# A change to a kernel

A Trainium2 kernel in raw Bass. Each change is traced through the code before it is run; then its result is given, and at the end why.

## The inputs

From the reference program:

~~~python
kernel_name = 'mk_prb_d2_jaxref_r8_5d6802'
~~~

The reference program's inputs, by name, type and shape:

~~~text
L0_attn_x: float32 [2, 512, 256]
L0_attn_rope_cache: float32 [512, 128]
L0_attn_position_ids: int32 [1, 512]
L0_attn_W_qkvz: float32 [256, 12288]
L0_attn_W_ba: float32 [256, 64]
L0_attn_conv_w: float32 [8192, 4]
L0_attn_dt_bias: float32 [32]
L0_attn_A_log: float32 [32]
L0_attn_norm_w: float32 [128]
L0_attn_W_out: float32 [4096, 256]
L0_ffn_w_gate_up: float32 [2048, 256]
L0_ffn_w_proj: float32 [256, 1024]
L1_attn_w_q: float32 [256, 256]
L1_attn_w_k: float32 [256, 64]
L1_attn_w_v: float32 [256, 64]
L1_attn_w_o: float32 [256, 256]
L1_attn_attn_norm_w: float32 [256]
L1_attn_moe_norm_w: float32 [256]
L1_attn_gate_w: float32 [256, 8]
L1_attn_w1: float32 [8, 256, 128]
L1_attn_w3: float32 [8, 256, 128]
L1_attn_w2: float32 [8, 128, 256]
L1_ffn_w1: float32 [1024, 256]
L1_ffn_b1: float32 [1024]
L1_ffn_w2: float32 [256, 1024]
L1_ffn_b2: float32 [256]
~~~

## The kernel

This version passes the check below. Parts that the changes do not touch are left out, as marked.

~~~python
from contextlib import ExitStack
import numpy as np
import concourse.bass as bass
from concourse import mybir
F32 = mybir.dt.float32
F32R = mybir.dt.float32r
BF16 = mybir.dt.bfloat16
I32 = mybir.dt.int32
ALU = mybir.AluOpType
ACT = mybir.ActivationFunctionType
AX = mybir.AxisListType.X
P = 128
B, T, D = 2, 512, 256
KD = D // P
HK, VR, DH = 16, 2, 128
C = 32
S = T // P
NT = B * S
BLK = (2 + VR) * DH
QKVZ = BLK + VR * DH
HC = VR * NT
W = HK * HC
# ... lines 23 to 26 left out
HEADS, KVH, HD = 16, 4, 16
REP = HEADS // KVH
SLOT = 32
TT = B * T // P
# ... lines 31 to 37 left out
        self.sem, self.per, self.unit = nc.alloc_semaphore(name, num=min(nc.free_semaphores)), per, unit
# ... lines 39 to 48 left out
class Chain:
    def __init__(self, engine, sig):
        self.engine, self.sig, self.n = engine, sig, 0
    def step(self, instruction):
        instruction.then_inc(self.sig.sem, 1)
        self.n += 1
        self.engine.wait_ge(self.sig.sem, self.n)
        return self.n - 1
def staged(nc, stage):
    return lambda n, shape, dt=F32: stage.enter_context(nc.sbuf_tensor(n, shape, dt))
# ... lines 59 to 61 left out
        at = next(stream, None)
# ... lines 63 to 68 left out
        at = next(stream, None)
        if at is not None:
            due.append((max(start + at, piece[0]), n, start, stream))
def build(nc, known, a, out):
    bank, pair = psum(nc)
    sb = lambda n, shape, dt=F32: nc.alloc_sbuf_tensor(n, shape, dt)
    dram = lambda n, shape: nc.dram_tensor(n, shape, F32, kind="Internal").ap()
    outer = ExitStack()
    m = {}
    m["yacc"] = sb("yacc", [P, NT, D])
    m["xT"] = sb("xT", [P, KD, NT, P])
# ... lines 80 to 86 stand in the diff
    with ExitStack() as stage:
        gdn(nc, a, c, pair, bank, staged(nc, stage), dram, m)
    sb = staged(nc, outer)
    m["xn"], m["gates"], m["aon"] = sb("l1_xn", [P, TT, D]), sb("gsc", [P, TT, EXPERTS]), sb("aon", [P, TT, D])
    m["l1w2T"] = sb("l1w2T", [P, 8, D], F32R)
    h1_at = nc.sbuf_base
    m["h1"] = sb("h1", [P, FF // P, B * T])
    m["h1_part"] = sb("h1_hi", [P, FF // P, B * T], F32R), nc.alloc_sbuf_tensor_at("h1_lo", [P, FF // P, B * T], F32R, offset=h1_at)
# ... lines 95 to 103 left out
        experts(nc, a, c, pair, bank, staged(nc, stage), m, out)
    return known
# ... lines 106 to 116 stand in the diff
    return c
def prep(s, a, c, bank, m, wide, more, small, ints, rows):
    xa, xT, tab, half = m["yacc"], m["xT"], m["tab"], c["half"]
    bn, mv, rs = m["stats"]
    part, col, *t = [ints[:, i * P:(i + 1) * P].bitcast(I32) for i in range(8)]
    wba, xn = small[:, 0:128].rearrange("p (k n) -> p k n", k=KD), wide.rearrange("p (n d) -> p n d", n=NT)
# ... lines 123 to 129 stand in the diff
    def on_sync(sp):
        yield START["x"]
# ... lines 132 to 142 stand in the diff
        pool.iota(part[:, :], pattern=[[0, P]], base=0, channel_multiplier=1).then_inc(s["iota"].sem, 1)
        pool.iota(col[:, :], pattern=[[1, P]], base=0, channel_multiplier=0).then_inc(s["iota"].sem, 1)
        yield START["prs"]
        pool.wait_ge(*s["pln"](2))
        pool.wait_ge(*s["const"]())
        pool.tensor_tensor(rs[:, 0:NT], rs[:, 0:NT], c["neghalf"][:, 0:NT], ALU.pow).then_inc(s["prs"].sem, 1)
    def on_vector(v):
        yield START["const"]
        v.wait_ge(*s["iota"]())
# ... lines 152 to 154 left out
        ch.step(v.tensor_copy(c["identb"][:, :], c["ident"][:, :]))
        ch.step(v.tensor_tensor(c["tri"][:, :], col[:, :], part[:, :], ALU.is_ge))
        ch.step(v.tensor_scalar(c["later"][:, :], c["tri"][:, :], 1.0, 1e30, ALU.subtract, ALU.mult))
# ... lines 158 to 171 left out
        v.wait_ge(*s["px"]())
        for i in range(NT):
            ins = v.bn_stats(bn[:, i, :], xa[:, i, :])
        ins.then_inc(s["pln"].sem, 1)
        v.wait_ge(*s["pln"](0))
        for i in range(NT):
            ins = v.bn_aggr(mv[:, i, :], bn[:, i, :])
        ins.then_inc(s["pln"].sem, 1)
        v.wait_ge(*s["pln"](1))
        v.tensor_scalar(rs[:, 0:NT], mv[:, :, 1], LN_EPS, None, ALU.add).then_inc(s["pln"].sem, 1)
        yield START["xn"]
        v.wait_ge(*s["prs"]())
        for i in range(NT):
            v.tensor_scalar(xn[:, i, :], xa[:, i, :], mv[:, i, 0:1], rs[:, i:i + 1], ALU.subtract, ALU.mult).then_inc(s["pln"].sem, 1)
        yield START["cwe"]
        v.wait_ge(*s["cwp"]())
        v.tensor_copy(m["cwall"][:, :, :], bank[3][:, 0:256].rearrange("p (j h) -> p h j", j=4)).then_inc(s["cwe"].sem, 1)
        yield START["ba"]
        gate = Chain(v, s["pgate"])
        v.wait_ge(*s["pba"]())
        v.wait_ge(*s["psmall"]())
# ... lines 193 to 195 left out
        v.wait_ge(*s["pact"](0))
        gate.step(v.tensor_scalar(tm[:, :], tm[:, :], 1.0, None, ALU.add))
        yield START["sp2"]
        v.wait_ge(*s["pact"](1))
        gate.step(v.scalar_tensor_tensor(sp_[:, :], ta[:, :], 0.0, sp_[:, :], ALU.max, ALU.add))
        gate.step(v.tensor_tensor(four(g), four(sp_), heads(alog), ALU.mult))
        gate.step(v.tensor_scalar(g[:, :], g[:, :], -1.0, None, ALU.mult))
        yield START["gc"]
# ... lines 204 to 217 stand in the diff
    def on_tensor(pe):
        yield START["xTp"]
        pe.wait_ge(*s["const"]())
        for n in range(NT + 2):
            if n >= 2:
                pe.wait_ge(*s["pxT"](n - 2))
            if n < NT:
                pe.wait_ge(*s["pln"](3 + n))
                for k in range(KD):
                    ins = pe.transpose(bank[n % 2][:, k * P:(k + 1) * P], xn[:, n, k * P:(k + 1) * P], c["ident"][:, :])
                ins.then_inc(s["pxTp"].sem, 1)
            if n == 2:
                pe.wait_ge(*s["pwba"]())
# ... lines 231 to 233 left out
        ins.then_inc(s["pba"].sem, 1)
        yield START["cwp"]
        pe.wait_ge(*s["pcw"]())
        pe.wait_ge(*s["const"]())
        for j in range(4):
            ins = pe.transpose(bank[3][:, j * 64:(j + 1) * 64], cwr[:, :, j], c["ident"][0:64, 0:64])
        ins.then_inc(s["cwp"].sem, 1)
        yield START["pgs"]
        pe.wait_ge(*s["pgate"](5))
        pe.wait_ge(*s["pact"](2))
        pe.matmul(bank[2][:, 0:W], c["tri"][:, :], g[:, :], start=True, stop=True)
        pe.matmul(bank[2][:, W:2 * W], c["ones"][:, :], g[:, :], start=True, stop=True).then_inc(s["pgsum"].sem, 1)
        yield START["pgT"]
        pe.wait_ge(*s["pgate"](6))
        for half_ in range(2):
            ins = pe.transpose(bank[3][:, half_ * P:(half_ + 1) * P], gc[:, half_ * P:(half_ + 1) * P], c["ident"][:, :])
        ins.then_inc(s["pgT"].sem, 1)
    def on_scalar(act):
        yield START["small"]
        act.dma_start(wba[:, :, :], a["L0_attn_W_ba"].rearrange("(k p) n -> p k n", p=P)).then_inc(s["pwba"].sem, 16)
        act.dma_start(cwr[:, :, :], a["L0_attn_conv_w"].rearrange("(h p) j -> h p j", p=P)).then_inc(s["pcw"].sem, 16)
        act.dma_start(dtb[:, :], a["L0_attn_dt_bias"].partition_broadcast(P)).then_inc(s["psmall"].sem, 16)
        act.dma_start(alog[:, :], a["L0_attn_A_log"].partition_broadcast(P)).then_inc(s["psmall"].sem, 16)
        act.dma_start(m["nw"][:, :], a["L0_attn_norm_w"].rearrange("(p o) -> p o", o=1)).then_inc(s["psmall"].sem, 16)
        yield START["xT"]
        for n in range(NT):
            act.wait_ge(*s["pxTp"](n))
            for k in range(KD):
                ins = act.copy(xT[:, k, n, :], bank[n % 2][:, k * P:(k + 1) * P])
            ins.then_inc(s["pxT"].sem, 1)
        yield START["asp"]
        act.wait_ge(*s["pgate"](1))
        act.wait_ge(*s["psmall"]())
        act.activation(alog[:, :], alog[:, :], ACT.Exp)
        act.activation(tm[:, :], tm[:, :], ACT.Exp, scale=-1.0).then_inc(s["pact"].sem, 1)
        yield START["asp2"]
        act.wait_ge(*s["pgate"](2))
        act.activation(sp_[:, :], tm[:, :], ACT.Ln).then_inc(s["pact"].sem, 1)
        yield START["abeta"]
        act.activation(tab[:, :, BETA, :, :], ba[:, :, 0:VR, :], ACT.Sigmoid).then_inc(s["pact"].sem, 1)
# ... lines 274 to 277 left out
        act.activation(tab[:, :, EL, :, :], bank[2][:, W:2 * W].rearrange("p (k h n) -> p k h n", k=HK, h=VR), ACT.Exp).then_inc(s["pact"].sem, 1)
    return {"sp": on_sync, "pool": on_gpsimd, "v": on_vector, "pe": on_tensor, "act": on_scalar}
# ... lines 280 to 283 left out
AT = {
# ... lines 285 to 309 left out
FINAL = {
# ... lines 311 to 320 left out
    "ogn": -264.95, "oTp": 1.55, "oT": 10.53, "wout0": 9.53, "wout1": -178.5, "y": 18.53, "RECUR": 95.11, "STEP": 8.31, "OUT": 20.41,
}
START = {
    "x": -358.07, "iota": -200.25, "small": -196.15, "const": -176.65, "q1in": 215.54, "q1out": 16.25, "fill": -63.99, "fill2": 35.07, "q0r": -108.49, "q0p": -40.98, "tb": -319.89,
    "px": -477.92, "prs": -636.27, "xn": -315.28, "xTp": -672.62, "xT": -24.66, "pba": 8.49, "abeta": -697.46, "ba": -88.85, "asp": -4.67, "sp1": -339.1, "asp2": -240.01, "sp2": -0.17,
    "pgs": -110.17, "gc": -449.23, "pgT": -164.44, "gp": -4.87, "atab": -223.98, "neg": -260.6, "g_d": -71.66, "qin": -373.76, "qin2": -104.04, "qc": -25.98, "qr": -7.16, "qm": -26.73,
    "qg": -3.78, "q0m": -25.93, "q0g": -25.84, "qp": 14.71, "qt": 15.85, "qe": 34.55, "r1": 122.43, "q1s": 157.11, "q1t": 162.67, "q1c": 180.04, "q1p": 19.51, "q1tp": 177.17, "q1e": 604,
    "f0x0": 36.81, "f0x1": 60.68, "f0in": 162.52, "f0": 63.3, "f0y": 496.56, "fill1": 99.2, "cwp": -336.22, "cwe": -39.9,
# ... lines 329 to 340 stand in the diff
    base = {}
    def placed(n, shape, dt=F32):
        base[n] = nc.sbuf_base
        return sb(n, shape, dt)
    rounded = lambda n, where, shape: nc.alloc_sbuf_tensor_at(n, shape, F32R, offset=base[where])
# ... lines 346 to 352 stand in the diff
    Td, Ud, P2, Tf, P4 = (placed(n, [P, HC, w]) for n, w in (("Td", C), ("Ud", C), ("P2", C), ("Tf", 2 * C), ("P4", 2 * C)))
    UB = many("UB", 2, [P, HC, P])
    sq, junk = sb("sq", [P, 2, 512]), sb("junk", [P, B, VR * DH])
    nk, nrm, ink, nq = (sb(n, [P, NT]) for n in ("nk", "nrm", "ink", "nq"))
    nqe, skd = many("nqe", 3, [P, NT]), many("skd", 3, [P, VR, NT])
    sk, nsk = sb("sk", [P, VR, NT]), sb("nsk", [P, VR, NT])
    blk, tb = sb("blk", [P, 272]), sb("tb", [P, 272])
    t512, p8 = sb("t512", [P, 512]), sb("p8", [P, 8, 8])
    St, Sd = sb("St", [P, B, VR, DH]), sb("Sd", [P, B, VR, DH])
    R, QS, V0, V2 = (many(n, 2, [P, VR, DH]) for n in ("R", "QS", "V0", "V2"))
    og, sz = sb("og", [P, NT, VR, DH]), many("sz", 2, [P, B, VR * DH])
    ss, rn = sb("ss", [P, S, B, VR]), sb("rn", [P, S, B, VR])
# ... lines 365 to 369 left out
    Ef, CMf = flat(E), flat(CM)
    tiles = lambda y: y[:, :, :].rearrange("p b (q t) -> p (b q) t", t=P)
    Y = lambda t, k: (Yk[k % 3][:, :, :], Yq[k % 2][:, :, :], Yv[:, 0, :, :], Yv[:, 1, :, :])[t]
    conv_w = lambda k, t: cw[:, (k + HK, k, k * VR + 2 * HK, k * VR + 2 * HK + 1)[t], :]
    chunks = lambda b_: b_[:, :].rearrange("p (m i) -> p m i", i=C)
    rows_of = lambda mask: c[mask][:, :].unsqueeze(1).to_broadcast([P, HC, C])
    halves = [slice(b * 2 * C, (b + 1) * 2 * C) for b in range(2)]
    quarters = [slice(g * C, (g + 1) * C) for g in range(4)]
    wide = lambda b_: b_[:, :].rearrange("p (m i) -> p m i", i=2 * C)
# ... lines 379 to 385 stand in the diff
    wb = [line(Yk[1]).bitcast(BF16)[:, i * 1024:(i + 1) * 1024] for i in range(2)] + [line(UB[1]).bitcast(BF16)[:, i * 1024:(i + 1) * 1024] for i in range(4)]
    tern, low = ([line(t).bitcast(BF16)[:, i * 1024:(i + 1) * 1024] for i in range(2)] for t in (kt[1], Yq[1]))
# ... lines 388 to 390 left out
    raw1 = [line(UB[0])[:, i * 1024:(i + 1) * 1024] for i in range(2)] + [line(Yk[2]), line(kt[2])]
    tern1, low1 = (line(Yq[0]).bitcast(BF16)[:, i * 1024:(i + 1) * 1024] for i in range(2))
# ... lines 393 to 399 stand in the diff
    f0acc = [t512[:, :], line(Td)]
    hidden = lambda n: hid[n // 4][:, n % 4 * 512:(n % 4 + 1) * 512]
    in_groups = lambda t: t.rearrange("p (g e) -> p g e", e=GR64)
    over_group = lambda t, g: t[:, g, :].unsqueeze(2).to_broadcast([P, 16, GR64])
    start = prep(s, a, c, bank, m, line(E), line(CM), line(Td), line(P4), t512[0:(2 + VR) * HK, :])
    at = lambda k: FIRST if k == 0 else FINAL if k == LAST else AT
    lane = lambda i: (i // 2, i % 2, (i % 2) * S + i // 2)
    both = lambda t, q: t[:, q:NT:S]
    pair3 = pair[1][:, :, :].rearrange("p b (q t) -> p (b q) t", t=P)
# ... lines 409 to 420 stand in the diff
            if k:
                sp.wait_ge(*s["proj"](3, k - 1))
            for i, h in ((1, k // 4 + 4), (0, k // 4)):
                sp.dma_start(wqk[:, i, :, :], Wq[:, :, h, 0:BLK]).then_inc(s["wqk"].sem, 16)
        yield at(k)["wv"]
        if k % 2 == 0:
            if k:
                sp.wait_ge(*s["proj"](7, k - 1))
            sp.dma_start(wv[:, :, :], Wq[:, :, k // 2 + 8, 0:BLK]).then_inc(s["wv"].sem, 16)
# ... lines 430 to 432 left out
        sp.dma_start(wz[:, :, :], Wq[:, :, k, BLK:QKVZ]).then_inc(s["wz"].sem, 16)
        if k >= 2:
            sp.wait_ge(*s["wout"](3, k - 2))
        if k:
            sp.wait_ge(*s["wo"](0, k - 1))
        sp.dma_start(wo[k % 2][:, :, :], Wo[:, k, :, :]).then_inc(s["wo"].sem, 16)
    def sp_blocks(sp, k):
        yield at(k)["cm"]
        sp.wait_ge(*s["CM"](1, k))
        for half in halves:
            sp.dma_start(cm_d[half, :, :], CMf[half, :, half]).then_inc(s["cm_out"].sem, 16)
        sp.wait_ge(*s["cm_out"](1, k))
# ... lines 445 to 451 stand in the diff
            sp.dma_start(blk[rows, 0:256].rearrange("m (j i) -> m j i", i=16), cm_d[rows, :, cols].rearrange("j m i -> m j i")).then_inc(s["blk"].sem, 16)
        yield at(k)["base"]
        sp.wait_ge(*s["sub"](17, k))
        sp.dma_start(t_d, tb[:, 0:256].rearrange("p (i c) -> p i c", c=16)).then_inc(s["tu_out"].sem, 16)
        sp.wait_ge(*s["tu_out"](0, k))
        sp.wait_ge(*s["TU0"](0, k))
        for q in range(8):
            rows = slice(q * 16, (q + 1) * 16)
            cols = slice(q % 2 * 16, (q % 2 + 1) * 16)
            sp.dma_start(Td[rows, :, cols], t_d[rows, :, :].rearrange("m i c -> i m c")).then_inc(s["base"].sem, 16)
    def pe_project(pe, k, t, name):
        w, of_batch = (wqk[:, 1 - t, :, :], k % 4) if t < 2 else (wv[:, :, :], k % 2 * 2 + t - 2)
        for b in range(B):
            for d in range(KD):
                yield at(k)[f"{name}{2 * b + d}"]
                if b + d == 0:
                    pe.wait_ge(*(s["wqk"](1, k // 4) if t < 2 else s["wv"](0, k // 2)))
                    if t == 0 and k == 0:
                        pe.wait_ge(*s["pxT"]())
                    elif t == 0:
                        pe.wait_ge(*s["vn"](3, k - 1))
                if t and d == 0:
# ... lines 474 to 501 stand in the diff
                ins = pe.transpose(bank[2 + half][:, u * P:(u + 1) * P], tiles(Y(t, k))[:, 4 * half + u, :], c["ident"][:, :])
            ins.then_inc(s[name].sem, 1)
    def pe_scores(pe, k, t, name, free):
        for half in range(2):
# ... lines 506 to 511 left out
    def pe_turn_v(pe, k, q):
# ... lines 513 to 517 left out
        for b in range(B):
            for h in range(VR):
                ins = pe.transpose(bank[q % 2][:, (2 * b + h) * P:(2 * b + h + 1) * P], Yv[:, h, b, q * P:(q + 1) * P], c["ident"][:, :])
        ins.then_inc(s["vTp"].sem, 1)
    def pe_blocks(pe, part, out, lhs, rhs):
        for i in part:
# ... lines 524 to 533 stand in the diff
        yield from pe_scores(pe, k, 0, "KK", "kt")
    def pe_query(pe, k):
        yield from pe_project(pe, k, 1, "pq")
        yield from pe_by_token(pe, k, 1, "qTp")
        yield from pe_scores(pe, k, 1, "QK", "sqq")
    def pe_value(pe, k):
# ... lines 540 to 542 left out
            yield at(k)[f"vT{q}"]
            pe_turn_v(pe, k, q)
    def pe_inverse(pe, k):
# ... lines 546 to 552 stand in the diff
        yield at(k)["TU16"]
        pe.wait_ge(*s["P16"](0, k))
        pe.wait_ge(*s["U0"](0, k))
        pe_blocks(pe, range(HC // 2), b3, lambda g, i: Ud[g, i, :], P2)
        yield at(k)["TU16x"]
        pe_blocks(pe, range(HC // 2, HC), b3, lambda g, i: Ud[g, i, :], P2).then_inc(s["T16p"].sem, 1)
# ... lines 559 to 563 left out
        ins.then_inc(s["P32p"].sem, 1)
# ... lines 565 to 570 left out
        ins.then_inc(s["TU32p"].sem, 1)
# ... lines 572 to 577 left out
        pe.wait_ge(*s["Tf"](0, k))
        for j in range(8):
            ins = lower(0, b3, j)
        ins.then_inc(s["P64p"].sem, 1)
# ... lines 582 to 584 left out
        pe.wait_ge(*s["UBd"](0, k))
        for j in range(8):
            low, up = lower(1, b2, j), upper(0, b3, j)
        low.then_inc(s["P64p"].sem, 1)
        up.then_inc(s["U64p"].sem, 1)
# ... lines 590 to 593 left out
        ins.then_inc(s["U64p"].sem, 1)
    def pe_z(pe, k):
        for q in range(S):
            then = at(k)["RECUR"] + 2 * at(k)["STEP"] * q
            yield then + at(k)["zp0"]
            pe.wait_ge(*s["wz"](0, k))
# ... lines 600 to 611 left out
    def pe_recur(pe, k):
# ... lines 613 to 658 left out
    def pe_finish(pe, k):
        for q in range(S):
            then = at(k)["RECUR"] + at(k)["OUT"] + 2 * at(k)["STEP"] * q
            yield then + at(k)["oTp"]
            pe.wait_ge(*s["ogn"](q, k))
            pe.wait_ge(*s["wo"](0, k))
            if q < S - 1:
                pe.wait_ge(*s["z"](q + 1, k))
            else:
                pe.wait_ge(*(s["z"](0, k + 1) if k + 1 < HK else s["y"](q - 1, k)))
# ... lines 669 to 680 left out
    def act_first_tap(act, k, t):
# ... lines 682 to 685 left out
        elif t >= 2 and k:
            act.wait_ge(*s["vTp"](3, k - 1))
# ... lines 688 to 693 left out
        if k == 0 and t == 0:
            act.wait_ge(*s["cwe"]())
        for b in range(B):
            act.wait_ge(*s["proj"](2 * t + b, k))
            act.activation(Y(t, k)[:, b, :], bank[b][:, :], ACT.Copy, scale=conv_w(k, t)[:, 3:4]).then_inc(s["tap0"].sem, 1)
    def act_silu(act, k, t):
        for b in range(B):
            act.wait_ge(*s["tap"](6 * t + 4 + b, k))
            act.activation(Y(t, k)[:, b, :], Y(t, k)[:, b, :], ACT.Silu).then_inc(s["Y"].sem, 1)
# ... lines 703 to 712 stand in the diff
        yield at(k)["ks"]
        act_silu(act, k, 0)
        for half in range(2):
            yield at(k)[f"kt{half}"]
            act.wait_ge(*s["kTp"](half, k))
# ... lines 718 to 727 left out
    def act_query(act, k):
# ... lines 729 to 732 left out
        for half in range(2):
            yield at(k)[f"sq{half}"]
            act.wait_ge(*s["qTp"](half, k))
# ... lines 736 to 738 left out
    def act_value(act, k):
# ... lines 740 to 744 left out
        for q in range(S):
            yield at(k)[f"vn{q}"]
            act.wait_ge(*s["vTp"](q, k))
            if q == 0:
                act.wait_ge(*s["nrm"](0, k))
# ... lines 750 to 754 left out
            for b in range(B):
                n = b * S + q
                ins = act.activation(vn[k % 2][:, n, :, :], bank[q % 2][:, b * 256:(b + 1) * 256].rearrange("p (h d) -> p h d", h=VR), ACT.Copy, scale=nrm[:, n:n + 1])
            ins.then_inc(s["vn"].sem, 1)
    def act_inverse(act, k):
        yield at(k)["P16c"]
        act.wait_ge(*s["P16p"](0, k))
        act.copy(P2[:, :, :], chunks(bank[2])).then_inc(s["P16"].sem, 1)
        yield at(k)["Tf"]
        act.wait_ge(*s["T16"](0, k))
# ... lines 765 to 771 stand in the diff
        yield at(k)["P32c"]
        act.wait_ge(*s["P32p"](0, k))
# ... lines 774 to 777 left out
        act.wait_ge(*s["TU32p"](0, k))
        act.copy(Tf[quarters[1], :, 0:C], chunks(bank[2])[quarters[1], :, :]).then_inc(s["T32"].sem, 1)
        for r, out in enumerate((bank[3], bank[2])):
            yield at(k)["P64ac" if r == 0 else "P64bc"]
            act.wait_ge(*s["P64p"](r, k))
            act.copy(P4[halves[1], 8 * r:8 * r + 8, :], wide(out)[halves[1], :, :]).then_inc(s["P64"].sem, 1)
        for r, out in enumerate((bank[3], bank[2])):
            yield at(k)["U64ac" if r == 0 else "U64bc"]
            act.wait_ge(*s["U64p"](r, k))
            act.copy(UB[k % 2][halves[0], 8 * r:8 * r + 8, halves[1]], wide(out)[halves[0], :, :]).then_inc(s["U64"].sem, 1)
    def act_z(act, k):
        for q in range(S):
            yield at(k)["RECUR"] + at(k)["z"] + 2 * at(k)["STEP"] * q
            act.wait_ge(*s["zp"](q, k))
            if S * k + q >= 2:
                act.wait_ge(*s["osz"](2 * (S * k + q - 2) + 1))
            act.activation(sz[q % 2][:, :, :], bank[7][:, :].rearrange("p (b e) -> p b e", b=B), ACT.Silu).then_inc(s["z"].sem, 1)
    def act_recur(act, k):
        for i in range(LANES):
            q, b, n = lane(i)
            then = at(k)["RECUR"] + at(k)["STEP"] * i
            if q:
                yield then + at(k)["QS"]
                act.wait_ge(*s["R"](i - 2, k))
                if k == 0 and i == 2:
                    act.wait_ge(*s["pact"](3))
# ... lines 804 to 847 left out
        for half in range(2):
# ... lines 849 to 882 left out
    def v_query(v, k):
# ... lines 884 to 891 left out
        v.tensor_scalar(nqe[k % 3][:, :], nq[:, :], L2_EPS, DH * RMS_EPS, ALU.add, ALU.mult).then_inc(s["nqe"].sem, 1)
        for h in range(VR):
            yield at(k)[f"AT{h}"]
            v.wait_ge(*s["QK"](1, k))
# ... lines 896 to 899 left out
            v.tensor_tensor(A[k % 2][:, h, :, :], pair3, E[:, h, :, :], ALU.mult).then_inc(s["AT"].sem, 1)
# ... lines 901 to 905 left out
    def v_inverse(v, k):
# ... lines 907 to 914 left out
        for i in range(1, 8):
            if i in (1, 4, 6):
                yield at(k)[f"sub{i // 2 - i // 4}"] if i > 1 else at(k)["sub0"]
            if i == 1:
                v.wait_ge(*s["blk"](7, k))
                if k:
                    v.wait_ge(*s["tu_out"](0, k - 1))
# ... lines 922 to 930 left out
        v.wait_ge(*s["base"](7, k))
        v.transpose(Ud[:, :, :], Td[:, :, :]).then_inc(s["U0"].sem, 1)
        yield at(k)["T16"]
        v.wait_ge(*s["T16p"](0, k))
# ... lines 935 to 938 left out
        yield at(k)["UBd"]
        v.wait_ge(*s["U16"](0, k))
# ... lines 941 to 947 stand in the diff
        yield at(k)["U32"]
        v.wait_ge(*s["TU32p"](0, k))
        if k >= 2:
            v.wait_ge(*s["TR"](7, k - 2))
        for lo, hi in (quarters[2:4], quarters[0:2]):
            if lo == quarters[0]:
                v.wait_ge(*s["T32"](0, k))
            ins = v.transpose(UB[k % 2][lo, :, hi], chunks(bank[2])[hi, :, :])
        ins.then_inc(s["U32"].sem, 1)
    def v_recur(v, k):
        for i in range(LANES):
# ... lines 959 to 961 left out
            if q:
# ... lines 963 to 968 left out
                if k == 0 and i == 2:
                    v.wait_ge(*s["pgate"](8))
# ... lines 971 to 973 left out
            if q < S - 1:
                yield then + at(k)["S"]
                v.wait_ge(*s["SU"](i, k))
                if q:
                    v.wait_ge(*s["Sd"](i - 2, k))
                    v.tensor_tensor(St[:, b, :, :], Sd[:, b, :, :], pS, ALU.add).then_inc(s["S"].sem, 1)
# ... lines 980 to 982 left out
                    v.tensor_copy(St[:, b, :, :], pS).then_inc(s["S"].sem, 1)
# ... lines 984 to 990 left out
            if q:
                v.wait_ge(*s["QS"](i - 2, k))
                v.tensor_tensor(og[:, n, :, :], QS[b][:, :, :], av, ALU.subtract).then_inc(s["og"].sem, 1)
            else:
                v.tensor_scalar(og[:, n, :, :], av, -1.0, None, ALU.mult).then_inc(s["og"].sem, 1)
    def v_finish(v, k):
        for q in range(S):
# ... lines 998 to 1000 left out
            if k:
                v.wait_ge(*s["rn"](q, k - 1))
            v.tensor_reduce(ss[:, q, :, :], junk[:, :, :].rearrange("p b (h d) -> p b h d", h=VR), AX, ALU.add).then_inc(s["red"].sem, 1)
            v.wait_ge(*s["red"](q, k))
            v.wait_ge(*s["nqe"](0, k))
            v.scalar_tensor_tensor(ss[:, q, :, :], ss[:, q, :, :], 1.0 / DH, both(nqe[k % 3], q).unsqueeze(2).to_broadcast([P, B, VR]), ALU.mult, ALU.add).then_inc(s["ms"].sem, 1)
            yield then + at(k)["y"]
            v.wait_ge(*s["wout"](q, k))
            ya = both(yacc, q)
# ... lines 1010 to 1015 stand in the diff
            pool.wait_ge(*s["norm"](3, k))
            pool.wait_ge(*s["Eexp"](2 * h + 1, k))
            pool.tensor_tensor(E[:, h, :, :], E[:, h, :, :], nsk[:, h, :].unsqueeze(2).to_broadcast([P, NT, P]), ALU.mult).then_inc(s["nE"].sem, 1)
        yield at(k)["nrm"]
# ... lines 1020 to 1022 left out
        pool.tensor_tensor(nrm[:, :], nk[:, :], c["poshalf"][:, 0:NT], ALU.pow).then_inc(s["nrm"].sem, 1)
    def pool_inverse(pool, k):
        yield at(k)["zero"]
        if k:
            pool.wait_ge(*s["TU32p"](0, k - 1))
            pool.wait_ge(*s["UBd"](0, k - 1))
        else:
            pool.wait_ge(*s["pact"](3))
        pool.memset(Td[:, :, :], 0.0).then_inc(s["TU0"].sem, 1)
    def pool_recur(pool, k):
        for i in range(LANES):
            q, b, n = lane(i)
            then = at(k)["RECUR"] + at(k)["STEP"] * i
            if 0 < q < S - 1:
                yield then + at(k)["Sd"]
                pool.wait_ge(*s["S"](i - 2, k))
                if k == 0:
                    pool.wait_ge(*s["pact"](3))
                pool.tensor_tensor(Sd[:, b, :, :], St[:, b, :, :], tab[:, k, EL, :, n].unsqueeze(2).to_broadcast([P, VR, DH]), ALU.mult).then_inc(s["Sd"].sem, 1)
# ... lines 1042 to 1044 left out
            pool.tensor_tensor(og[:, n, :, :], og[:, n, :, :], sz[q % 2][:, b, :].rearrange("p (h d) -> p h d", h=VR), ALU.mult).then_inc(s["osz"].sem, 1)
    def pool_finish(pool, k):
        for q in range(S):
# ... lines 1048 to 1050 left out
            pool.tensor_tensor(rn[:, q, :, :], ss[:, q, :, :], c["neghalf"][:, 0:B * VR].rearrange("p (b h) -> p b h", b=B), ALU.pow).then_inc(s["rn"].sem, 1)
            yield then + at(k)["ogn"]
            pool.wait_ge(*s["rn"](q, k))
            o = both(og, q)
            pool.tensor_tensor(o, o, rn[:, q, :, :].unsqueeze(3).to_broadcast([P, B, VR, DH]), ALU.mult).then_inc(s["ogn"].sem, 1)
# ... lines 1056 to 1066 left out
    def v_units(v):
        yield START["tb"]
        v.memset(tb[:, :], 0.0).then_inc(s["tb0"].sem, 1)
        v.wait_ge(*s["tb0"](0))
        v.memset(tb[:, 0:256:17], 1.0).then_inc(s["tb0"].sem, 1)
        v.wait_ge(*s["tb0"](1))
# ... lines 1073 to 1095 left out
    def pool_ternary(pool):
        ch = Chain(pool, s["qpool"])
        for g in range(6):
# ... lines 1099 to 1102 left out
            pool.wait_ge(*s["qsign"](g))
            ch.step(pool.tensor_tensor(q, q, sign[g], ALU.mult))
            yield then + 2.0 if g else START["q0p"] + 2.0
# ... lines 1106 to 1112 stand in the diff
    pooled = lambda g: s["qpool"](4 * g + 3)
    def pe_turned_weights(pe):
# ... lines 1115 to 1136 left out
    def sp_second(sp):
        yield START["q1in"]
        sp.wait_ge(*s["TR"](7, LAST - 1))
        sp.dma_start(line(UB[0]).rearrange("p (t d) -> p t d", d=D), a["L1_ffn_w1"].rearrange("(t p) d -> p t d", p=P)).then_inc(s["qin1"].sem, 16)
        sp.wait_ge(*s["KSp"](5, LAST - 1))
        sp.wait_ge(*s["SU"](5, LAST - 1))
# ... lines 1143 to 1147 left out
    def v_second(v):
        for i in range(2):
            for u in range(2):
# ... lines 1151 to 1153 left out
                v.tensor_reduce(s2[:, 2 * i + u:2 * i + u + 1], raw1[2 * i + u], AX, ALU.add, apply_absolute_value=True).then_inc(s["abs1"].sem, 1)
# ... lines 1155 to 1157 left out
        v.tensor_reduce(s2[:, 4:6], total, AX, ALU.add).then_inc(s["thr1"].sem, 1)
        v.wait_ge(*s["thr1"](0))
        v.tensor_scalar(s2[:, 0:2], s2[:, 4:6], 1.0 / (FF * D), 0.7, ALU.mult, ALU.mult).then_inc(s["thr1"].sem, 1)
        v.wait_ge(*s["thr1"](1))
        v.tensor_scalar(s2[:, 2:4], s2[:, 0:2], -1.0, None, ALU.mult).then_inc(s["thr1"].sem, 1)
# ... lines 1163 to 1174 left out
    def pe_second(pe):
# ... lines 1176 to 1216 left out
    def pe_forward(pe):
        for n in range(16):
# ... lines 1219 to 1224 left out
            elif n == 1:
                pe.wait_ge(*s["U64"](1, LAST))
# ... lines 1227 to 1252 left out
    def act_forward(act):
        for n in range(16):
            yield START["f0"] + FSTEP * (n + 1)
            act.wait_ge(*s["f0hid"](2 * n))
            if n == 0:
                act.wait_ge(*s["vTp"](3, LAST))
# ... lines 1259 to 1263 left out
            if n == 0:
                act.wait_ge(*s["sub"](17, LAST))
            elif n == 8:
                act.wait_ge(*s["P32p"](0, LAST))
                act.wait_ge(*s["U16"](0, LAST))
# ... lines 1269 to 1272 left out
            act.activation(f0sq[n % 2] if n % 8 else f0acc[n // 8], hidden(n), ACT.Square).then_inc(s["f0sq"].sem, 1)
    def pool_parts(pool):
# ... lines 1275 to 1281 stand in the diff
            pool.tensor_copy(hi[:, :, :, :], x).then_inc(s["f0xhi"].sem, 1)
            pool.wait_ge(*s["f0xhi"](b))
            yield START[f"f0x{b}"] + 2.0
            pool.tensor_tensor(lo[:, :, :, :], x, hi[:, :, :, :].bitcast(F32), ALU.subtract).then_inc(s["f0xlo"].sem, 1)
    def pool_forward(pool):
        for n in range(16):
            if n % 8:
# ... lines 1289 to 1293 left out
                pool.tensor_tensor(acc, acc, f0sq[n % 2], ALU.add).then_inc(s["f0acc"].sem, 1)
        yield START["f0"] + FSTEP * 18
        pool.wait_ge(*s["f0ms"]())
        pool.tensor_tensor(rt[:, :], rt[:, :], c["neghalf"][:, 0:TT], ALU.pow).then_inc(s["f0r"].sem, 1)
    def v_forward(v):
        for n in range(16):
# ... lines 1300 to 1302 left out
            if n == 4:
                v.wait_ge(*s["P64p"](1, LAST))
                v.wait_ge(*s["cm_out"](1, LAST))
            elif n == 8:
                v.wait_ge(*s["AV"](7, LAST - 1))
            elif n == 12:
                v.wait_ge(*s["TR"](1, LAST - 1))
# ... lines 1310 to 1312 left out
        v.tensor_scalar(rt[:, :], bank[2][:, 0:TT], 1.0 / FF, float(np.finfo(np.float32).eps), ALU.mult, ALU.add).then_inc(s["f0ms"].sem, 1)
        yield START["f0y"]
        v.wait_ge(*s["f0r"]())
        v.wait_ge(*s["y"](3, LAST))
        for t in range(TT):
            v.wait_ge(*s["f0dn"](t // 2))
            v.scalar_tensor_tensor(yacc[:, t, :], bank[t // 2][:, t % 2 * D:(t % 2 + 1) * D], rt[:, t:t + 1], yacc[:, t, :], ALU.mult, ALU.add).then_inc(s["f0y"].sem, 1)
    def streams(engine, kinds, first, last):
        in_order([(TURN * k, f(engine, k)) for k in range(HK) for f in kinds] + [(0.0, f(engine)) for f in first] + [(TURN * LAST, f(engine)) for f in last])
    def on_sync(sp):
        streams(sp, (sp_rows, sp_weights, sp_blocks), (start["sp"], sp_ternary), (sp_forward, sp_second))
    def on_vector(v):
        streams(v, (v_key, v_query, v_value, v_inverse, v_recur, v_finish), (start["v"], v_units, v_ternary), (v_forward, v_second))
# ... lines 1326 to 1334 stand in the diff
        yield START["fill1"]
# ... lines 1336 to 1346 stand in the diff
    on_scalar(nc.scalar)
    on_tensor(nc.tensor)
# ... lines 1349 to 1357 left out
        ins = pe.transpose(bank[t % 2][:, k * P:(k + 1) * P], src[:, t, k * P:(k + 1) * P], c["ident"][:, :])
    ins.then_inc(s[tag].sem, 1)
QK = HEADS + KVH
def layer1_in(nc, a, c, pair, bank, am, lm, m):
# ... lines 1362 to 1366 left out
    h1, w2T, b1, b2, wo, gw, mn = (m[n] for n in ("h1", "l1w2T", "b1", "b2", "l1_wo", "gw", "mn"))
    parts, vp, qs = am("qk_parts", [P, 3, TT, QK * HD], BF16), am("vp", [P, TT, KVH, SLOT]), am("qs", [P, TT, KVH, P], BF16)
# ... lines 1369 to 1379 left out
    half = lambda i, k: qkv(i)[:, :, 0:QK * HD].rearrange("p t (h e two) -> p t h e two", e=HD // 2, two=2)[:, :, :, :, k]
# ... lines 1381 to 1456 left out
                    act.copy(parts[:, n, two(j), :], flat[:, two(j), :]).then_inc(s["part"].sem, 1)
# ... lines 1458 to 1571 left out
def attention(nc, c, pair, bank, am, m, t_):
# ... lines 1573 to 1575 left out
    parts, qs0, kT, vp, by_query, by_key = (t_[n] for n in ("parts", "qs", "kT", "vp", "by_query", "by_key"))
# ... lines 1577 to 1591 left out
        for i, part in enumerate(Q_PARTS):
# ... lines 1593 to 1603 left out
        for half in range(2):
# ... lines 1605 to 1607 left out
    def pe_second(pe, r):
        for half in range(2):
# ... lines 1610 to 1623 left out
            pe.matmul(top[i % 2][:, width - P:width], c["identb"][:, :], by_query[:, :], start=False, stop=True, skip_group_check=True).then_inc(s["sc"].sem, 1)
    def pe_exp(pe, r):
        b = r % B
        for i in range(2 * QT):
            kt, gp = divmod(i, 2)
# ... lines 1629 to 1660 left out
        for half in range(2):
# ... lines 1662 to 1666 left out
        for half in range(2):
# ... lines 1668 to 1671 left out
    def act_exp(act, r):
        for i in range(2 * QT):
            kt, gp = divmod(i, 2)
# ... lines 1675 to 1686 left out
    def v_max(v, r):
        x, n, rows = mx[r % 2], nm[r % 2], qs[r % 2]
# ... lines 1689 to 1735 left out
def experts(nc, a, c, pair, bank, am, m, out):
# ... lines 1737 to 1739 left out
    wo, gw, mn, w2T = (m[n] for n in ("l1_wo", "gw", "mn", "l1w2T"))
# ... lines 1741 to 1745 left out
    before = am("before", [P, EXPERTS, EXPERTS])
# ... lines 1747 to 1794 left out
            ins.then_inc(s["part"].sem, 1)
# ... lines 1796 to 1805 left out
                ins.then_inc(s["wo"].sem, 1)
# ... lines 1807 to 1937 left out
~~~

## The check

Each version is built for the chip and then run in the instruction-level simulator with its race detector on. The run must end, and the outputs must be finite and agree with the reference within bounds. A version can fail by a data race, a semaphore race, a deadlock, NaN or inf, wrong values, a read of memory that it has not written, or a refusal by the build. The simulator fills memory that was never written with NaN and refuses most reads of bytes that still belong to an earlier tile.

## Change 1, to the kernel above

~~~diff
--- before.py
+++ after.py
@@ -80,7 +80,8 @@
     m["tab"] = sb("tab", [P, HK, KINDS, VR, NT])
     m["nw"], m["cwall"] = sb("nw", [P, 1]), sb("cwall", [P, (2 + VR) * HK, 4])
     m["stats"] = sb("bn", [P, NT, 6]), sb("mv", [P, NT, 2]), sb("rs", [P, 16])
-    m["g_d"] = nc.dram_tensor("g_d", [3, HK, HC * P], BF16, kind="Internal").ap()
+    m["g_d"] = dram("g_d", [HK, HC * P])
+    m["ngc"] = sb("ngc", [P, W])
     m["up_d"], m["down_d"] = dram("up_d", [P, KD, 2 * FF]), dram("down_d", [P, FF // P, D])
     m["up1_d"], m["down1_d"] = dram("up1_d", [P, KD, FF]), dram("down1_d", [P, FF // P, D])
     c = constants(nc)
@@ -106,11 +107,11 @@
 def psum(nc):
     pair = [nc.alloc_psum_tensor(f"banks{i}", [P, 2, 512], F32) for i in range(4)]
     return [pair[i // 2][:, i % 2, :] for i in range(8)], pair
-PREP = {"px": -B, "pwba": -1, "psmall": -3, "pcw": -1, "cwp": 1, "cwe": 1, "iota": 2, "const": 15, "pln": 3 + NT, "prs": 1, "pxTp": NT, "pxT": NT, "pba": 1, "pgate": 9, "pact": 4, "pgsum": 1, "pgT": 1, "pgp": 5, "pg_d": -6}
+PREP = {"px": -B, "pwba": -1, "psmall": -3, "pcw": -1, "cwp": 1, "cwe": 1, "iota": 2, "const": 15, "pln": 3 + NT, "prs": 1, "pxTp": NT, "pxT": NT, "pba": 1, "pgate": 9, "pact": 4, "pgsum": 1, "pgT": 1, "pgp": 1, "pg_d": -2}
 def constants(nc):
     con = lambda n, shape, dt=F32: nc.alloc_sbuf_tensor("c_" + n, shape, dt)
     c = {"ident": con("ident", [P, P]), "identb": con("identb", [P, P], BF16), "ones": con("ones", [P, P]), "tri": con("tri", [P, P]),
-         "later": con("later", [P, P], BF16)}
+         "later": con("later", [P, P])}
     c["half"] = con("half", [P, 32])
     c["lo16"] = con("lo16", [P, C], I32)
     c["neghalf"], c["poshalf"] = c["half"][:, 0:16], c["half"][:, 16:32]
@@ -123,7 +124,6 @@
     dtb, alog, pf, pg = (small[:, 128 + i * 32:160 + i * 32] for i in range(4))
     cwr = rows.rearrange("p (c j) -> p c j", j=4)
     ta, tm, sp_, g, gc, gT = (more[:, i * W:(i + 1) * W] for i in range(6))
-    gp = more[:, 6 * W:8 * W].bitcast(BF16)[:, 0:3 * W].rearrange("p (i w) -> p i w", i=3)
     four = lambda t: t[:, :].rearrange("p (k h n) -> p k h n", k=HK, h=VR)
     heads = lambda t: t[:, :].rearrange("p (k h) -> p k h", k=HK).unsqueeze(3).to_broadcast([P, HK, VR, NT])
     ba = bank[2][:, :].rearrange("p (n k c) -> p k c n", n=NT, k=HK)
@@ -132,11 +132,10 @@
         for b in range(B):
             sp.dma_start(xa[:, b * S:(b + 1) * S, :], a["L0_attn_x"][b].rearrange("(q p) d -> p q d", p=P)).then_inc(s["px"].sem, 16)
         yield START["g_d"]
-        sp.wait_ge(*s["pgp"](4))
+        sp.wait_ge(*s["pgp"](0))
         for half_ in range(2):
-            for i in range(3):
-                rows = m["g_d"][i, half_ * 8:(half_ + 1) * 8, :].rearrange("k (m t) -> (k m) t", t=P)
-                sp.dma_start(rows, gp[:, i, half_ * P:(half_ + 1) * P]).then_inc(s["pg_d"].sem, 16)
+            rows = m["g_d"][half_ * 8:(half_ + 1) * 8, :].rearrange("k (m t) -> (k m) t", t=P)
+            sp.dma_start(rows, gT[:, half_ * P:(half_ + 1) * P]).then_inc(s["pg_d"].sem, 16)
         sp.wait_ge(*s["pg_d"]())
     def on_gpsimd(pool):
         yield START["iota"]
@@ -204,14 +203,10 @@
         v.wait_ge(*s["pgsum"]())
         gate.step(v.tensor_copy(gc[:, :], bank[2][:, 0:W]))
         gate.step(v.tensor_tensor(tm[:, :], bank[2][:, W:2 * W], gc[:, :], ALU.subtract))
-        parts = Chain(v, s["pgp"])
+        v.tensor_scalar(m["ngc"][:, :], gc[:, :], -1.0, None, ALU.mult)
         yield START["gp"]
         v.wait_ge(*s["pgT"]())
-        v.tensor_copy(gT[:, :], bank[3][:, 0:W])
-        for i in range(3):
-            parts.step(v.tensor_copy(gp[:, i, :], bank[3][:, 0:W] if i == 0 else gT[:, :]))
-            if i < 2:
-                parts.step(v.tensor_tensor(gT[:, :], gT[:, :], gp[:, i, :], ALU.subtract))
+        v.tensor_copy(gT[:, :], bank[3][:, 0:W]).then_inc(s["pgp"].sem, 1)
         yield START["neg"]
         v.wait_ge(*s["pact"](3))
         gate.step(v.tensor_scalar(tab[:, :, NEG_EG, :, :], tab[:, :, EG, :, :], -1.0, None, ALU.mult))
@@ -329,12 +324,12 @@
 }
 def gdn(nc, a, c, pair, bank, sb, dram, m):
     s = signals(nc, {
-        "wqk": -2, "wv": -1, "wz": -1, "wo": -1, "gl": -2, "cm_out": -2, "blk": -8, "tu_out": -1, "base": -8,
-        "proj": 8, "Ep": 4, "kTp": 2, "KK": 2, "qTp": 2, "QK": 2, "vTp": 4, "P16p": 1, "T16p": 1, "P32p": 1, "TU32p": 1, "P64p": 2, "U64p": 2,
+        "wqk": -2, "wv": -1, "wz": -1, "wo": -1, "gl": -1, "gm": 2, "cm_out": -2, "blk": -8, "tu_out": -1, "base": -8,
+        "proj": 8, "kTp": 2, "KK": 2, "qTp": 2, "QK": 2, "vTp": 4, "P16p": 1, "T16p": 1, "P32p": 1, "TU32p": 1, "P64p": 2, "U64p": 2,
         "zp": 4, "KSp": 6, "TR": 8, "SU": 6, "AV": 8, "oTp": 4, "wout": 4,
         "tap0": 8, "Y": 8, "Eexp": 4, "sqk": 2, "kt": 2, "sqq": 2, "P16": 1, "P32": 1, "T32": 1, "P64": 2, "U64": 2, "vn": 4, "z": 4, "QS": 6, "V2": 6, "V0": 8, "ssq": 4, "oT": 4,
         "tap": 24, "nks": 1, "norm": 4, "skd": 1, "nqs": 1, "nqe": 1, "CM": 2, "AT": 2, "sub": 18, "U0": 1, "T16": 1, "U16": 1, "U32": 1, "R": 6, "S": 6, "og": 8, "red": 4, "ms": 4, "y": 4,
-        "nE": 2, "nrm": 1, "TU0": 1, "UBd": 1, "Tf": 1, "Sd": 4, "osz": 8, "rn": 4, "ogn": 4, "zero": 6, "tb0": 2,
+        "nE": 2, "nrm": 1, "TU0": 1, "UBd": 1, "Tf": 1, "Sd": 4, "osz": 8, "rn": 4, "ogn": 4, "zero": 4, "tb0": 2,
         "qinA": -1, "qinB": -1, "qinC": -1, "qin1": -1, "qin2": -2, "qcast": 6, "qabs": 6, "qsign": 6, "qthr": 12, "qcmp": 10, "qpool": 24, "qlow": 4, "qtp": 10, "qtc": 10, "qout0": -5, "qout1": -5, "abs1": 4, "sum1": 1, "thr1": 3,
         "f0wg": -1, "f0wu": -2, "f0w2": -2, "f0hid": 32, "f0xhi": 2, "f0xlo": 2, "f0act": 16, "f0h": 16, "f0sq": 16, "f0acc": 14, "f0ss": 1, "f0ms": 1, "f0r": 1, "f0dn": 4, "f0y": 8} | PREP)
     tab, cw, xT, yacc = m["tab"], m["cwall"], m["xT"], m["yacc"]
@@ -346,7 +341,8 @@
     many = lambda n, count, shape: [placed(f"{n}{i}", shape) for i in range(count)]
     wqk, wv = placed("wqk", [P, 2, KD, BLK]), sb("wv", [P, KD, BLK])
     wz, wo = sb("wz", [P, KD, VR * DH]), many("wo", 2, [P, VR, D])
-    GL, GR = placed("GL", [6, HC, P], BF16), placed("GR", [6, HC, P], BF16)
+    GB = placed("GB", [P, HC, P])
+    base["GB_end"] = base["GB"] + HC * P * 2
     Yk, Yq, Yv = many("Yk", 3, [P, B, T]), many("Yq", 2, [P, B, T]), sb("Yv", [P, VR, B, T])
     kt, vn = many("kt", 3, [P, NT, DH]), many("vn", 2, [P, NT, VR, DH])
     E, CM, A = sb("E", [P, VR, NT, P]), sb("CM", [P, VR, NT, P]), many("A", 2, [P, VR, NT, P])
@@ -379,7 +375,7 @@
     GR64, LAST = 64, HK - 1
     line = lambda t: t[tuple([slice(None)] * len(t.shape))].rearrange({3: "p a b -> p (a b)", 4: "p a b c -> p (a b c)", 2: "p a -> p a"}[len(t.shape)])
     gsum, gsc, gth = (sb("q" + n, [P, 6, 16], dt) for n, dt in (("sum", F32), ("scale", BF16), ("thr", F32)))
-    s2, rt = sb("q_s2", [P, 6]), sb("f0_r", [P, TT])
+    s2, rt = sb("q_s2", [P, 6]), p8[:, 0, :]
     bits = int(np.float32(1e-8).view(np.uint32))
     least = float(np.uint32((bits + 0x7FFF + (bits >> 16 & 1)) & 0xFFFF0000).view(np.float32))
     raw = [line(t)[:, i * 1024:(i + 1) * 1024] for t in (A[1], vn[1], og) for i in range(2)]
@@ -393,7 +389,7 @@
     gate_r = rounded("f0_gate", "wqk", [P, KD, FF])
     up_r = [rounded(f"f0_up{d}", where, [P, FF]) for d, where in enumerate(("Yk1", "kt1"))]
     up_f = [gate_r[:, k, :] for k in range(KD)] + [t[:, :] for t in up_r]
-    f0x = [[rounded(f"f0_x_{part}{b}", where, [P, KD, S, P]) for b, where in enumerate(homes)] for part, homes in (("hi", ("GL", "Tf")), ("lo", ("GR", "P4")))]
+    f0x = [[rounded(f"f0_x_{part}{b}", where, [P, KD, S, P]) for b, where in enumerate(homes)] for part, homes in (("hi", ("GB", "Tf")), ("lo", ("GB_end", "P4")))]
     down_f = [line(t).rearrange("p (f d) -> p f d", d=D) for t in (wv, sq)]
     hid = [line(t) for t in (E, CM, A[0], vn[0])]
     f0hs, f0sq = ([line(Yv)[:, (2 * i + u) * 512:(2 * i + u + 1) * 512] for u in range(2)] for i in range(2))
@@ -409,12 +405,10 @@
     def sp_rows(sp, k):
         yield at(k)["g"]
         if k:
-            sp.wait_ge(*s["Ep"](3, k - 1))
+            sp.wait_ge(*s["Eexp"](3, k - 1))
         else:
-            sp.wait_ge(*s["zero"](1))
             sp.wait_ge(*s["pg_d"]())
-        sp.dma_start(GL[0:3, :, :], m["g_d"][:, k, :].rearrange("r (m t) -> r m t", t=P)).then_inc(s["gl"].sem, 16)
-        sp.dma_start(GR[3:6, :, :], m["g_d"][:, k, :].rearrange("r (m t) -> r m t", t=P)).then_inc(s["gl"].sem, 16)
+        sp.dma_start(GB[:, :, :].rearrange("p m t -> p (m t)"), m["g_d"][k, :].partition_broadcast(P)).then_inc(s["gl"].sem, 16)
     def sp_weights(sp, k):
         yield at(k)["wqk"]
         if k % 4 == 0:
@@ -445,7 +439,7 @@
         if k:
             sp.wait_ge(*s["sub"](17, k - 1))
         else:
-            sp.wait_ge(*s["zero"](2))
+            sp.wait_ge(*s["zero"](0))
         for q in range(8):
             rows = slice(q * 16, (q + 1) * 16)
             cols = slice(q % 4 * 16, (q % 4 + 1) * 16)
@@ -474,28 +468,15 @@
                     pe.wait_ge(*s["tap"](6 * t - 2 + b, k))
                 ins = pe.matmul(bank[b][:, :], xT[:, d, b * S + of_batch, :], w[:, d, :], start=(d == 0), stop=(d == KD - 1))
             ins.then_inc(s["proj"].sem, 1)
-    def pe_decay(pe, k, r):
-        if r == 0:
-            pe.wait_ge(*s["gl"](1, k))
-            if k:
-                pe.wait_ge(*s["AT"](1, k - 1))
-            else:
-                pe.wait_ge(*s["pact"](3))
-        if r >= 2:
-            pe.wait_ge(*s["Eexp"](r - 2, k))
-        out = bank[2 + r % 2]
-        pe.matmul(out[:, :], c["identb"][:, :], c["later"][:, :].unsqueeze(1).to_broadcast([P, 4, P]), start=True, stop=False, skip_group_check=True)
-        for j in range(4):
-            ins = pe.matmul(out[:, j * P:(j + 1) * P], GL[0:6, 4 * r + j, :], GR[0:6, 4 * r + j, :], start=False, stop=True, skip_group_check=True)
-        ins.then_inc(s["Ep"].sem, 1)
     def pe_by_token(pe, k, t, name):
         for half in range(2):
             yield at(k)[f"{'kT' if t == 0 else 'qT'}{half}"]
             pe.wait_ge(*s["Y"](2 * t + half, k))
             if t == 0:
-                pe.wait_ge(*s["Eexp"](2 + half, k))
                 if k:
                     pe.wait_ge(*s["U64"](1 - half, k - 1))
+                else:
+                    pe.wait_ge(*(s["pgp"]() if half else s["pact"](3)))
             else:
                 pe.wait_ge(*s["CM"](1, k))
             for u in range(4):
@@ -524,10 +505,6 @@
             for g in quarters:
                 ins = pe.matmul(out[g, i * C:(i + 1) * C], lhs(g, i), rhs[g, i, :], start=True, stop=True)
         return ins
-    def pe_decays(pe, k):
-        for r in range(4):
-            yield at(k)[f"E{r}"]
-            pe_decay(pe, k, r)
     def pe_key(pe, k):
         yield from pe_project(pe, k, 0, "pk")
         yield from pe_by_token(pe, k, 0, "kTp")
@@ -546,7 +523,7 @@
         b2, b3 = bank[2], bank[3]
         yield at(k)["P16"]
         pe.wait_ge(*s["base"](7, k))
-        pe.wait_ge(*(s["Eexp"](3, k + 1) if k + 1 < HK else s["AT"](1, k)))
+        pe.wait_ge(*s["AT"](1, k))
         pe_blocks(pe, range(HC // 2), b2, lambda g, i: CMf[g, i, g], Td)
         yield at(k)["P16x"]
         pe_blocks(pe, range(HC // 2, HC), b2, lambda g, i: CMf[g, i, g], Td).then_inc(s["P16p"].sem, 1)
@@ -703,10 +680,12 @@
     def act_decays(act, k):
         for r in range(4):
             yield at(k)[f"exp{r}"]
-            act.wait_ge(*s["Ep"](r, k))
+            act.wait_ge(*s["gm"](r // 2, k))
             if k and r == 0:
                 act.wait_ge(*s["AT"](1, k - 1))
-            act.activation(Ef[:, 4 * r:4 * r + 4, :], bank[2 + r % 2][:, :].rearrange("p (m i) -> p m i", i=P), ACT.Exp).then_inc(s["Eexp"].sem, 1)
+            for i in range(4 * r, 4 * r + 4):
+                ins = act.activation(Ef[:, i, :], GB[:, i, :], ACT.Exp, bias=m["ngc"][:, k * HC + i:k * HC + i + 1])
+            ins.then_inc(s["Eexp"].sem, 1)
     def act_key(act, k):
         yield at(k)["k0"]
         act_first_tap(act, k, 0)
@@ -765,7 +744,7 @@
         if k:
             act.wait_ge(*s["P64p"](1, k - 1))
         else:
-            act.wait_ge(*s["zero"](4))
+            act.wait_ge(*s["zero"](1))
         for g in range(2):
             ins = act.copy(Tf[quarters[g], :, g * C:(g + 1) * C], Td[quarters[g], :, :])
         ins.then_inc(s["Tf"].sem, 1)
@@ -941,7 +920,7 @@
         if k >= 2:
             v.wait_ge(*s["TR"](7, k - 2))
         else:
-            v.wait_ge(*s["zero"](4 + k))
+            v.wait_ge(*s["zero"](2 + k))
         for g in quarters:
             ins = v.tensor_copy(UB[k % 2][g, :, g], Ud[g, :, :])
         ins.then_inc(s["UBd"].sem, 1)
@@ -1010,6 +989,12 @@
             if k:
                 v.wait_ge(*s["y"](q, k - 1))
             v.tensor_tensor(ya, ya, bank[7][:, :].rearrange("p (b d) -> p b d", b=B), ALU.add).then_inc(s["y"].sem, 1)
+    def pool_decays(pool, k):
+        for h in range(VR):
+            yield at(k)[f"E{h}"]
+            pool.wait_ge(*s["gl"](0, k))
+            part = GB[:, h * NT:(h + 1) * NT, :]
+            pool.tensor_tensor(part, part, c["later"][:, :].unsqueeze(1).to_broadcast([P, NT, P]), ALU.add).then_inc(s["gm"].sem, 1)
     def pool_key(pool, k):
         for h in range(VR):
             yield at(k)[f"nE{h}"]
@@ -1106,7 +1091,7 @@
             ch.step(pool.tensor_tensor(in_groups(q), in_groups(q), over_group(gsc, g), ALU.mult))
             yield then + 4.0
             if g == 0:
-                pool.wait_ge(*s["pgp"](4))
+                pool.wait_ge(*s["pgp"](0))
             ch.step(pool.tensor_tensor(q, q, w, ALU.subtract))
             yield then + 6.0
             ch.step(pool.tensor_tensor(w, w, q, ALU.add))
@@ -1275,7 +1260,7 @@
         for b in range(B):
             yield START[f"f0x{b}"]
             if b == 0:
-                pool.wait_ge(*s["Ep"](3, LAST))
+                pool.wait_ge(*s["Eexp"](3, LAST))
             else:
                 pool.wait_ge(*s["U64p"](1, LAST))
             hi, lo, x = f0x[0][b], f0x[1][b], xT[:, :, b * S:(b + 1) * S, :]
@@ -1326,9 +1311,6 @@
     def pool_fill(pool):
         yield START["fill"]
         pool.wait_ge(*s["pln"]())
-        pool.memset(GL[:, :, :], 1.0).then_inc(s["zero"].sem, 1)
-        pool.memset(GR[:, :, :], -1.0).then_inc(s["zero"].sem, 1)
-        yield START["fill2"]
         pool.memset(blk[:, :], 0.0).then_inc(s["zero"].sem, 1)
         pool.memset(Tf[:, :, :], 0.0).then_inc(s["zero"].sem, 1)
         pool.memset(UB[0][:, :, :], 0.0).then_inc(s["zero"].sem, 1)
@@ -1336,11 +1318,11 @@
         pool.wait_ge(*s["qtp"](5))
         pool.memset(UB[1][:, :, :], 0.0).then_inc(s["zero"].sem, 1)
     def on_gpsimd(pool):
-        streams(pool, (pool_key, pool_inverse, pool_recur, pool_finish), (start["pool"], pool_fill, pool_ternary), (pool_parts, pool_forward))
+        streams(pool, (pool_decays, pool_key, pool_inverse, pool_recur, pool_finish), (start["pool"], pool_fill, pool_ternary), (pool_parts, pool_forward))
     def on_scalar(act):
         streams(act, (act_decays, act_key, act_query, act_value, act_inverse, act_z, act_recur, act_finish), (start["act"], act_cast, act_magnitude, act_sign, act_turned_weights), (act_forward, act_second))
     def on_tensor(pe):
-        streams(pe, (pe_decays, pe_key, pe_query, pe_value, pe_inverse, pe_z, pe_recur, pe_finish), (start["pe"], pe_turned_weights), (pe_forward, pe_second))
+        streams(pe, (pe_key, pe_query, pe_value, pe_inverse, pe_z, pe_recur, pe_finish), (start["pe"], pe_turned_weights), (pe_forward, pe_second))
     on_sync(nc.sync)
     on_vector(nc.vector)
     on_gpsimd(nc.gpsimd)
~~~

### Trace

1. Hunks in order.
- `g_d` becomes F32 `[HK, HC*P]`; new `ngc` `[P, W]`.
- `pgp` 5→1, `pg_d` 6→2; `later` BF16→F32.
- The `gp` split is gone. SP stores two `gT` halves. Vector writes `ngc` and one `gT` copy.
- `gl` 2→1, `gm` 2 added, `Ep` removed, `zero` 6→4.
- `GL`/`GR` become `GB` with alias base `GB_end`; `rt` moves into `p8`; `f0x` homes change.
- `sp_rows` loads one broadcast; the `blk` wait moves to `zero(0)`.
- `pe_decay`/`pe_decays` are removed; the waits of `kT` and `P16` change.
- `act_decays` reads `GB` with bias `ngc`; the `zero` indices of `Tf` and `UBd` shift.
- `pool_decays` is new; ternary waits `pgp(0)`; `pool_parts` waits `Eexp(3, LAST)`; `pool_fill` loses two memsets and `fill2`.

2. Is the arithmetic the same? The old rows gave GL = (three g parts, 1,1,1) and GR = (-1,-1,-1, three g parts), so out[p,t] = g[t] - g[p] + later[p,t]. The new form adds `later` to `GB[p,i,t]` = gc[t], then applies `ACT.Exp` with bias -gc[p]. `later` is (tri-1)*1e30, so masked entries are about -1e30 and exp gives 0. The value is finite and equal in meaning.

3. Do the layouts match? `four` orders W as (k h n), HC = 16 per k. Transposed half 0 has partition = k*16+m for k 0..7, and `g_d[0:8]` viewed `(k m) t` receives it; half 1 takes k 8..15. `GB` for k is `g_d[k,:]`, 2048 floats, viewed (m t). The bias column is `k*HC+i`: 0..15 for k=0, 112..127 for k=7, 240..255 for k=15. `Ef[:, i, :]` uses the same i = h*NT+n.

4. Who writes `ngc` before Scalar reads it? `v.tensor_scalar(m["ngc"]...)` has no increment. Its input `gc` was settled by `gate.step`, which waits. The next Vector instruction, the `gT` copy, increments `pgp`. The Vector queue is strict FIFO (the Trainium skill, PSUM page), and the bn_stats loop uses the same last-instruction signal. That loop alone is weak support, but the path is `pgp(0)` → SP stores → `pg_d()` → `gl(0,0)` → Pool → `gm(0,0)` → Scalar. The later increment stands behind the ngc write in one in-order pipe, and a long DMA round trip follows. No overlap is visible.

5. DRAM and `GB` reuse. Two stores give `pg_d` 32 and `sp.wait_ge(*s["pg_d"]())` waits for all. The load for k=1 waits `Eexp(3,0)`, the last reader of `GB` rows 12..15; Scalar runs in order, so the earlier rows are read. k=15 waits `Eexp(3,14)`. Each k issues one DMA, matching `gl: -1`. A broadcast source is allowed, since the DMA page permits a source to repeat, and no dtype changes on SP.

6. `pool_decays`. h=0 covers rows 0..7, h=1 rows 8..15. Scalar r=0,1 wait `gm(0,k)` and r=2,3 wait `gm(1,k)`, so the rows are complete. Both operands are SBUF, legal for Pool. `later` is ready because the prep stream on Pool waits `const()` at `prs`. Is E0(0) queued behind it? `prs` is clamped to at least -200.25 by the iota slot; the FIRST value of `E0` is left out.

7. Is E safe to overwrite? `act.wait_ge(*s["AT"](1, k - 1))` remains at r=0. At k=0, E holds `xn`, read by the PE transposes; Scalar's own xT stream waits every `pxTp`. CM at k=0 holds `gT`; its write follows Eexp, hence gm, gl and pg_d, through nE. The chain still closes.

8. PSUM banks 2 and 3 after removal of the decays. At k=0 half 0 writes bank 2 after `pact(3)`, the wait the old decay used; half 1 writes bank 3 after `pgp()`, the reader of the pgT result. At k≥1, half 0 waits `U64(1,k-1)`, the bank 2 reader, and half 1 waits `U64(0,k-1)`, the bank 3 reader. `P16` writes bank 2 after `AT(1,k)`, which reads `pair3` over both banks; no k+1 decay lies between now. Banks used by `pe_turned_weights` are left out.

9. `zero` indices: blk 0, Tf 1, UB0 2, UB1 3. Waits are `zero(0)`, `zero(1)`, `zero(2 + k)` for k=0,1. All four match. The three memsets move from 35.07 to -63.99. Prep storage is E, CM, Td, P4 and t512, none of them cleared here; the printed early aliases are A1, vn1, og, Yk1, UB1, kt1 and Yq1, also disjoint. Lines 388 to 390 are left out.

10. Aliases. One `f0x` part is 2*4*128*4 = 4096 B. `GB` is 8192 B and `GB_end` is base + 4096, so hi and lo fill it exactly. Writing waits `Eexp(3, LAST)`. `rt` is `p8[:,0,:]`, 8 columns for TT=8. `p8` serves base inversion, and the rt write comes after hidden units 0..15, whose squares wait `sub(17, LAST)` on Scalar. Its content is dead by then.

11. Space. `GB` equals the old pair (4096+4096). `ngc` adds 1024 and `later` 256; `rt` gives back 32, so growth is 1248 B. Printed gdn tiles come to 184312 B. The outer ones are 18756 B plus `tab` at 1024 per kind (at least four kinds are named), and `constants` about 2560 B. That is near 209724 B against about 212,800, before the unprinted lines 365 to 369. With four kinds, an `oT` of 2048 B would still leave about 1.0 KB. The total is tight and cannot be closed.

12. Can the queues deadlock? The Scalar queue now blocks at exp0(k) until Pool reaches E0(k), instead of PE. Pool E0(k) needs only `gl`, hence `Eexp(3,k-1)`, so it does not need AT(k-1). One way to a cycle is a Pool item ahead of E0(k) that awaits a Scalar item behind exp0(k), such as `qsign(g)`, or `z` through osz. E0 and exp0 times sit in AT, FIRST and FINAL, left out and unchanged. `E0` was placed for the PE queue, so this stays the main open risk, with no printed line showing a cycle. P16 losing its Eexp wait loosens the graph.

13. Weighing: no certain fault appears in values, indices, banks or counts. Open are queue order (a deadlock) and a tight build. The riskiest new access is Scalar's read of `ngc` and `GB`, closed by `act.wait_ge(*s["gm"](r // 2, k))` with `pool.wait_ge(*s["gl"](0, k))`. The forecast is a pass.

Verdict before the run: it passes the check (chance of passing: 68 in 100).

### Result

The version passed the check.

## Why change 1 passed

A near version failed with a data race:

~~~text
PsumBankConflict: PSUM bank conflict (core 0): Activation READ(banks1) and the earlier DVE READ(banks1) both use PSUM bank 2, partitions 0-31, and nothing orders them: the earlier instruction is DVE instruction #56 and engine Activation is only synchronized with DVE instructions through #55.
Prior Instruction I-716 : DVE TensorScalarPtr wait:S[pgate]>=8 out=[dt.float32@ngc_set:[[256, 128], [1, 256]]] in=[dt.float32@banks1_set:[[1024, 128], [1, 256]], -1] op0=AluOpType.mult reverse0=False op1=AluOpType.bypass reverse1=False apply_transpose=False is_tensor_scalar_addr=False is_scalar_tensor_tensor=False is_tensor_tensor_scan=False negate_second_output=False 
[cut]
~~~

From that version to this one:

~~~diff
--- before.py
+++ after.py
@@ -204,5 +204,5 @@
         gate.step(v.tensor_copy(gc[:, :], bank[2][:, 0:W]))
         gate.step(v.tensor_tensor(tm[:, :], bank[2][:, W:2 * W], gc[:, :], ALU.subtract))
-        v.tensor_scalar(m["ngc"][:, :], bank[2][:, 0:W], -1.0, None, ALU.mult)
+        v.tensor_scalar(m["ngc"][:, :], gc[:, :], -1.0, None, ALU.mult)
         yield START["gp"]
         v.wait_ge(*s["pgT"]())
~~~

The easy place to break is the source of `ngc`. `gate.step(v.tensor_tensor(tm[:, :], bank[2][:, W:2 * W], gc[:, :], ALU.subtract))` is the last Vector read of bank 2 that carries a `pgate` step. Scalar then reads the same bank in the `EL` activation, `bank[2][:, W:2 * W]`; its wait is left out, so that it is the Activation READ is likely.

This version computes `ngc` from `gc[:, :]`. That is SBUF, and `gate.step(v.tensor_copy(gc[:, :], bank[2][:, 0:W]))` has already been waited for. No Vector read of bank 2 is left behind the last step.

The near version read `bank[2][:, 0:W]` instead. Its message shows exactly that instruction: `wait:S[pgate]>=8`, input `banks1_set`, output `ngc_set`. It is DVE #56 and has no increment, while Activation is synchronized only through #55, likely the `tm` subtraction. If the Activation READ is the `EL` one, the columns are disjoint (0 to 255 against 256 to 511), but both reads fall in bank 2.

The rule is in the Trainium skill's PSUM page and in the message: two engines may not access one bank and 32-partition quadrant unordered, read against read included. The page records wrong read data and status 1004 on trn2; the near version on a chip was not run.

The trace in hindsight. The forecast was right, but the deciding point was only half reached. Step 4 says "Its input `gc` was settled by `gate.step`", and so names the input that protects, yet uses it for the data dependence alone; it does not say that `gc` lies in SBUF and so keeps this read off bank 2. Step 8 checks banks 2 and 3 only for the removed decays and never asks about Vector and Scalar both reading bank 2. Step 13 names the `gm` and `gl` chain as the riskiest access.

The recount gives 184312, 18756, 209724 and a growth of 1248 bytes, as written.

Steps 6, 8, 9, 11 and 12 touch left-out lines. The pass settles, for the build and simulator, the tight space total of step 11 and the queue-cycle doubt of step 12.

To carry over. When a change adds a Vector read near a hand-off of a PSUM bank to Scalar, in a 32-partition quadrant that Scalar also uses, check that it reads an SBUF copy or is ordered with Scalar's read, for example by an increment that Scalar waits for on it or on a later Vector compute instruction or drain (not on a trailing nop), or by its own wait for Scalar's read; disjoint columns and two reads do not excuse it.
